# A change to a kernel

A Trainium2 kernel in Tile for eight cores. Each change is traced through the code before it is run; then its result is given, and at the end why.

## The inputs

From the reference program:

~~~python
kernel_name = 'mk_decoder_preln_d1_seqx_r8_5b6403'
~~~

The reference program's inputs, by name, type and shape, before any split over the cores:

~~~text
x: bfloat16 [32, 128, 128]
ctx_1024: bfloat16 [32, 77, 128]
L0_attn_Wq: bfloat16 [128, 128]
L0_attn_bq: bfloat16 [128]
L0_attn_Wk: bfloat16 [128, 128]
L0_attn_bk: bfloat16 [128]
L0_attn_Wv: bfloat16 [128, 128]
L0_attn_bv: bfloat16 [128]
L0_attn_Wp: bfloat16 [128, 128]
L0_attn_bp: bfloat16 [128]
L0_xattn_Wq: bfloat16 [128, 128]
L0_xattn_bq: bfloat16 [128]
L0_xattn_Wk: bfloat16 [128, 128]
L0_xattn_bk: bfloat16 [128]
L0_xattn_Wv: bfloat16 [128, 128]
L0_xattn_bv: bfloat16 [128]
L0_xattn_Wo: bfloat16 [128, 128]
L0_xattn_bo: bfloat16 [128]
L0_ffn_Wg: bfloat16 [128, 8]
L0_ffn_bg: bfloat16 [8]
L0_ffn_W1: bfloat16 [8, 128, 512]
L0_ffn_b1: bfloat16 [8, 512]
L0_ffn_W2: bfloat16 [8, 512, 128]
L0_ffn_b2: bfloat16 [8, 128]
L0_ffn_gamma: bfloat16 [128]
L0_ffn_beta: bfloat16 [128]
~~~

## The kernel

This version passes the check below.

~~~python
import numpy as np
import ml_dtypes
from contextlib import ExitStack
from concourse import bass, mybir
from concourse.libnrt import (
    PhysicalAddress,
    get_dma_mask_from_physical,
    logical_to_physical_core_id,
)
BF = mybir.dt.bfloat16
F32 = mybir.dt.float32
ACT = mybir.ActivationFunctionType
OP = mybir.AluOpType
AX = mybir.AxisListType
ET = mybir.EngineType
SHARD = ("core_a", "core_b", "hbm")
PSUM = bass.MemoryType.PSUM
NK = 77
VW = 56
SC = float(1.0 / np.sqrt(8.0))
def input_shard_spec():
    return {"x": (SHARD, None, None), "ctx_1024": (SHARD, None, None)}
def _consts():
    d = np.arange(128)
    inv = 1.0 / 10000.0 ** (np.arange(0, 8, 2, dtype=np.float32) / 8)
    fr = np.arange(128, dtype=np.float32)[None, :] * inv[(d % 8) // 2][:, None]
    cos = np.cos(fr)
    sin = np.sin(fr) * np.where(d % 2 == 0, -1.0, 1.0)[:, None]
    f32 = np.concatenate([cos, sin], axis=1).astype(np.float32)
    mask = np.zeros((128, 4, 128), np.float32)
    for j in range(4):
        mask[(d % 32) // 8 == j, j, :] = 1.0
    bf = np.concatenate([np.eye(128, dtype=np.float32), mask.reshape(128, 512)], axis=1)
    return f32, bf.astype(ml_dtypes.bfloat16)
def kernel(tc, ins, outs):
    nc = tc.nc
    out = outs[0]
    f32c, bfc = _consts()
    d_f32 = nc.inline_tensor(f32c, name="c_f32")
    d_bf = nc.inline_tensor(bfc, name="c_bf")
    P = lambda s: "L0_" + s
    with ExitStack() as ctx:
        cpool = ctx.enter_context(tc.tile_pool(name="const", bufs=1))
        wk = ctx.enter_context(tc.tile_pool(name="work", bufs=2))
        hp = ctx.enter_context(tc.tile_pool(name="hid", bufs=3))
        ps_s = ctx.enter_context(tc.tile_pool(name="ps_s", bufs=2, space=PSUM))
        ps_m = ctx.enter_context(tc.tile_pool(name="ps_m", bufs=3, space=PSUM))
        ps_w = ctx.enter_context(tc.tile_pool(name="ps_w", bufs=1, space=PSUM))
        ctx.enter_context(tc.manual_schedule())
        def ct(name, shape, dt=BF):
            return cpool.tile(shape, dt, name=name)
        def mps(shape, dt=F32):
            return ps_m.tile(shape, dt, name="mp", tag="mp")
        sp = nc.sync
        xb = ct("xb", [128, 4, 128])
        cb = ct("cb", [128, 640])
        cf = ct("cf", [128, 256], F32)
        ident = cb[:, 0:128]
        mask4 = cb[:, 128:640].rearrange("p (j t) -> p j t", j=4)
        cosT, sinT = cf[:, 0:128], cf[:, 128:256]
        ones = ct("ones", [128, 256])
        nc.vector.memset(ones[:], 1.0)
        nhalf = ct("nhalf", [128, 2], F32)
        nc.vector.memset(nhalf[:], -0.5)
        eps = ct("eps", [128, 1], F32)
        nc.vector.memset(eps[:], 1e-5)
        rows = ct("rows", [128, 10, 128])
        BQ, BK, BQS, BKS, BV, BP, CQ, CK, CV, CO = range(10)
        nc.gpsimd.memset(rows[:], 0.0)
        xv = ins["x"][:, :, :].rearrange("b t d -> t b d")
        sp.dma_start(out=xb[:, 0:2, :], in_=xv[:, 0:2, :])
        sp.dma_start(out=xb[:, 2:4, :], in_=xv[:, 2:4, :])
        sp.dma_start(out=cb[:], in_=d_bf[:, :])
        def loadw(name, key, eng=sp):
            t = ct(name, [128, 128])
            eng.dma_start(out=t[:], in_=ins[P(key)][:, :])
            return t
        def loadrow(i, key, eng=sp):
            eng.dma_start(out=rows[0:1, i, :], in_=ins[P(key)][None, :])
        wq = loadw("wq", "attn_Wq")
        wkk = loadw("wk", "attn_Wk")
        loadrow(BQ, "attn_bq")
        loadrow(BK, "attn_bk")
        sp.dma_start(out=cf[:], in_=d_f32[:, :])
        wv = loadw("wv", "attn_Wv")
        loadrow(BV, "attn_bv")
        cx = ct("cx", [NK, 4, 128])
        sp.dma_start(out=cx[:], in_=ins["ctx_1024"][:, :, :].rearrange("b k d -> k b d"))
        w2r = ct("w2r", [128, 4, 128])
        WK2, WV2, WQ2, WO2 = range(4)
        def loadx(i, key):
            sp.dma_start(out=w2r[:, i, :], in_=ins[P("xattn_" + key)][:, :])
        loadx(WK2, "Wk")
        loadx(WV2, "Wv")
        loadx(WQ2, "Wq")
        loadx(WO2, "Wo")
        loadrow(CK, "xattn_bk")
        loadrow(CV, "xattn_bv")
        wp = loadw("wp", "attn_Wp")
        loadrow(BP, "attn_bp")
        loadrow(CQ, "xattn_bq")
        loadrow(CO, "xattn_bo")
        xp = ct("xp", [128, 2, 2, 128])
        for p in range(2):
            sp.dma_start(
                out=xp[:, p],
                in_=ins["x"][2 * p : 2 * p + 2, :, :].flatten().rearrange("(t i d) -> t i d", i=2, d=128),
            )
        w1 = ct("w1", [128, 8, 512])
        wl = ct("wl", [128, 8, 512])
        wg = ct("wg", [128, 8])
        wgl = ct("wgl", [128, 8])
        w2 = ct("w2", [128, 8, 4, 128])
        b2 = ct("b2", [128, 2, 128])
        gam = ct("gam", [128, 128])
        bet = ct("bet", [128, 128])
        nc.gpsimd.memset(b2[:], 0.0)
        W1 = ins[P("ffn_W1")]
        sp.dma_start(out=wg[0:127, :], in_=ins[P("ffn_Wg")][0:127, :])
        sp.dma_start(out=wg[127:128, :], in_=ins[P("ffn_bg")][None, :])
        sp.dma_start(out=wgl[:], in_=ins[P("ffn_Wg")][127:128, :].to_broadcast([128, 8]))
        sp.dma_start(out=w1[0:127, :, :], in_=W1[:, 0:127, :].rearrange("e d h -> d e h"))
        sp.dma_start(out=w1[127:128, :, :], in_=ins[P("ffn_b1")][:, :].unsqueeze(0))
        sp.dma_start(
            out=wl[:], in_=W1[:, 127:128, :].rearrange("e o h -> o e h").to_broadcast([128, 8, 512])
        )
        sp.dma_start(
            out=w2[:], in_=ins[P("ffn_W2")][:, :, :].rearrange("e (c p) d -> p e c d", p=128)
        )
        for b in range(2):
            sp.dma_start(out=b2[8 * b : 8 * b + 8, b, :], in_=ins[P("ffn_b2")][:, :])
        sp.dma_start(out=gam[:], in_=ins[P("ffn_gamma")][None, :].to_broadcast([128, 128]))
        sp.dma_start(out=bet[:], in_=ins[P("ffn_beta")][None, :].to_broadcast([128, 128]))
        onesp = ct("onesp", [128, VW])
        nc.gpsimd.memset(onesp[:], 0.0)
        nc.gpsimd.memset(onesp[:, 24:32], 1.0)
        va = [ct(f"va{p}", [128, 2, 16, VW]) for p in range(2)]
        vx = ct("vx", [NK, 4, 16, VW])
        for p in range(2):
            nc.vector.memset(va[p][:], 0.0)
        xhb = [ct(f"xhb{p}", [128, 2, 128]) for p in range(2)]
        cbb = [ct(f"cbb{p}", [128, 128]) for p in range(2)]
        every = [ct(f"every{p}", [128, 8, 2, 128]) for p in range(2)]
        wsw = ct("wsw", [128, 2, 128])
        def swap(copy, dst, src):
            o = dst.rearrange("p (c s) -> p c s", s=2)
            v = src.rearrange("p (c s) -> p c s", s=2)
            copy(out=o[:, :, 0], in_=v[:, :, 1])
            copy(out=o[:, :, 1], in_=v[:, :, 0])
        def ln_moments(srcs):
            n = len(srcs)
            st = wk.tile([128, n, 6], F32, name="st", tag=f"st{n}")
            mv = wk.tile([128, n, 2], F32, name="mv", tag=f"mv{n}", bufs=4)
            for i, src in enumerate(srcs):
                nc.vector.bn_stats(out=st[:, i, :], in_=src)
            for i in range(n):
                nc.vector.bn_aggr(out=mv[:, i, :], in_=st[:, i, :])
            return mv
        def ln_stats(srcs):
            n = len(srcs)
            mv = ln_moments(srcs)
            ve = wk.tile([128, n], F32, name="ve", tag=f"ve{n}")
            nc.vector.tensor_scalar(
                out=ve[:].unsqueeze(2), in0=mv[:, :, 1:2], scalar1=1e-5, scalar2=None, op0=OP.add
            )
            rs = wk.tile([128, n], F32, name="rs", tag=f"rs{n}", bufs=4)
            nc.gpsimd.tensor_tensor(out=rs[:], in0=ve[:], in1=nhalf[:, 0:n], op=OP.pow)
            return mv, rs
        def ln_apply(dst, src, mv, rs, i=0):
            nc.vector.tensor_scalar(
                out=dst,
                in0=src,
                scalar1=mv[:, i, 0:1],
                scalar2=rs[:, i : i + 1],
                op0=OP.subtract,
                op1=OP.mult,
            )
        flat = lambda t: t.rearrange("p b t -> p (b t)")
        pself = [[ct(f"ps{b}{h}", [128, 8, 128]) for h in range(2)] for b in range(4)]
        pcross = [[ct(f"pc{b}{h}", [NK, 8, 128]) for h in range(2)] for b in range(4)]
        xhT = [ct(f"xhT{p}", [128, 2, 128]) for p in range(2)]
        comb = [ct(f"comb{p}", [128, 2, 8], F32) for p in range(2)]
        acc = [ct(f"acc{p}", [128, 2, 128], F32) for p in range(2)]
        xbt = [ct(f"xbt{p}", [128, 2, 128], F32) for p in range(2)]
        xh = [ct(f"xh{p}", [128, 2, 128], F32) for p in range(2)]
        q2m = [ct(f"q2m{b}", [128, 4, 128]) for b in range(4)]
        xn = [ct(f"xn{p}", [128, 2, 128]) for p in range(2)]
        xt = [ct(f"xt{p}", [128, 2, 128]) for p in range(2)]
        n2 = [ct(f"n2{b}", [128, 128]) for b in range(4)]
        t2 = [ct(f"t2{b}", [128, 128]) for b in range(4)]
        qk = [ct(f"qk{p}", [128, 2, 256]) for p in range(2)]
        qm = [ct(f"qm{p}", [128, 2, 4, 128]) for p in range(2)]
        def ln1(p):
            src = [xb[:, 2 * p + b, :] for b in range(2)]
            mv = ln_moments(src)
            lv = wk.tile([128, 2], F32, name="lv", tag="lv")
            nc.scalar.activation(out=lv[:].unsqueeze(2), in_=mv[:, :, 1:2], func=ACT.Ln, bias=eps[:])
            rs = wk.tile([128, 2], F32, name="rs", tag="rs2", bufs=4)
            nc.scalar.activation(out=rs[:], in_=lv[:], func=ACT.Exp, scale=-0.5)
            sts1[p] = src, mv, rs
        def ln1_apply(p):
            src, mv, rs = sts1[p]
            for b in range(2):
                ln_apply(xn[p][:, b, :], src[b], mv, rs, b)
        def tr1(p):
            pt = mps([128, 2, 128], BF)
            for b in range(2):
                nc.tensor.transpose(pt[:, b, :], xn[p][:, b, :], ident)
            nc.scalar.copy(out=xt[p][:], in_=pt[:])
        def proj(p):
            if p == 0:
                pq = ps_s.tile([128, 4, 256], F32, name="pq", tag="s")
                qs = [pq[:, i, :] for i in range(4)]
                halves = [pq[:, 0:2, :], pq[:, 2:4, :]]
            else:
                halves = [mps([128, 2, 256]) for _ in range(2)]
                qs = [h[:, i, :] for h in halves for i in range(2)]
            for i, (w, r) in enumerate(
                ((wq[:], BQ), (wkk[:], BK), (wsw[:, 0, :], BQS), (wsw[:, 1, :], BKS))
            ):
                nc.tensor.matmul(qs[i], rows[:, r, :], ones[:], start=True, stop=False)
                nc.tensor.matmul(qs[i], w, flat(xt[p][:]), start=False, stop=True)
            return halves
        def rope(p, pq, bs):
            n = len(bs)
            sl = slice(128 * bs[0], 128 * bs[-1] + 128)
            ta = wk.tile([128, 2, n, 128], BF, name="ta", tag=f"ta{n}")
            tb = wk.tile([128, 2, n, 128], BF, name="tb", tag=f"tb{n}")
            for t, i, cs in ((ta, 0, cosT), (tb, 1, sinT)):
                nc.vector.tensor_tensor(
                    out=t[:],
                    in0=pq[i][:, :, sl].rearrange("p i (b t) -> p i b t", b=n),
                    in1=cs.unsqueeze(1).unsqueeze(1).to_broadcast([128, 2, n, 128]),
                    op=OP.mult,
                )
            nc.vector.tensor_tensor(
                out=qk[p][:, :, sl], in0=ta[:].rearrange("p i b t -> p i (b t)"),
                in1=tb[:].rearrange("p i b t -> p i (b t)"), op=OP.add,
            )
            for b in bs:
                nc.vector.tensor_tensor(
                    out=qm[p][:, b],
                    in0=qk[p][:, 0:1, 128 * b : 128 * b + 128].to_broadcast([128, 4, 128]),
                    in1=mask4,
                    op=OP.mult,
                )
        def vself(p):
            pv = mps([128, 2, 128])
            for b in range(2):
                nc.tensor.matmul(pv[:, b, :], ones[:, 0:128], rows[:, BV, :], start=True, stop=False)
                nc.tensor.matmul(pv[:, b, :], xt[p][:, b, :], wv[:], start=False, stop=True)
            for b in range(2):
                nc.scalar.copy(out=va[p][:, b, :, 24:32], in_=pv[:, b, :].rearrange("p (h d) -> p h d", d=8))
        stile = {}
        def smm(i, hf):
            b = i % 4
            if i < 4:
                p, r = divmod(b, 2)
                n, keys, q = 128, qk[p][:, 1, 128 * r : 128 * r + 128], qm[p][:, r]
            else:
                n, keys, q = NK, kx[:, b, :], q2m[b][:]
            s = ps_s.tile([128, 2, 512], F32, name="s", tag="s")
            for gg in range(2):
                g = 2 * hf + gg
                nc.tensor.matmul(
                    s[0:n, gg, :],
                    keys[32 * g : 32 * g + 32, :],
                    q[32 * g : 32 * g + 32, :, :].rearrange("p j t -> p (j t)"),
                    start=True,
                    stop=True,
                )
            stile[i, hf] = (s, n)
        def sexp(i, hf):
            s, n = stile.pop((i, hf))
            nc.scalar.activation(
                out=(pself if i < 4 else pcross)[i % 4][hf][:].rearrange("p h t -> p (h t)"),
                in_=s[0:n].rearrange("p a t -> p (a t)"),
                func=ACT.Exp,
                scale=SC,
            )
        def values(n, probs, vals):
            po = mps([128, 2, 128])
            for nd in range(2):
                for j in range(4):
                    for g in range(4):
                        h = 4 * g + j
                        lo = 24 - 8 * j
                        v = vals[:, h, lo : lo + 32] if nd == 0 else onesp[0:n, lo : lo + 32]
                        nc.tensor.matmul(
                            po[32 * g : 32 * g + 32, nd, :],
                            v,
                            probs[h // 8][:, h % 8, :],
                            start=j == 0,
                            stop=j == 3,
                        )
            return po
        ots = [ct(f"ots{p}", [128, 2, 128]) for p in range(2)]
        otc = [ct(f"otc{p}", [128, 2, 128]) for p in range(2)]
        sts = [None] * 8
        sts1 = {}
        po = {}
        def pv(i):
            b = i % 4
            if i < 4:
                po[i] = values(128, pself[b], va[b // 2][:, b % 2])
            else:
                po[i] = values(NK, pcross[b], vx[:, b])
        def norm_ln(i):
            lds[i] = wk.tile([128, 128], F32, name="ld", tag="ld")
            nc.scalar.activation(out=lds[i][:], in_=po[i][:, 1], func=ACT.Ln)
        def norm_exp(i):
            p, r = divmod(i % 4, 2)
            rc = ct(f"rc{i}", [128, 128], F32)
            nc.scalar.activation(out=rc[:], in_=lds.pop(i)[:], func=ACT.Exp, scale=-1.0)
            ot = (ots if i < 4 else otc)[p]
            nc.vector.tensor_tensor(out=ot[:, r, :], in0=po.pop(i)[:, 0], in1=rc[:], op=OP.mult)
        def x1(i):
            p, r = divmod(i, 2)
            x = xps[i] = mps([128, 128])
            nc.tensor.matmul(x[:], ident, xb[:, i, :], start=True, stop=False)
            nc.tensor.matmul(x[:], ones[:, 0:128], rows[:, BP, :], start=False, stop=False)
            nc.tensor.matmul(x[:], ots[p][:, r, :], wp[:], start=False, stop=True)
            sts[i] = ln_stats([x[:]])
        def x2(p):
            if p == 0:
                x = xps[4] = mps([128, 2, 128])
            else:
                x = xps[5] = ps_w.tile([128, 2, 128], F32, name="x2", tag="wps")
            for i in range(2):
                nc.tensor.matmul(x[:, i, :], ident, xp[:, p, i, :], start=True, stop=False)
                for bias in (BP, CO):
                    nc.tensor.matmul(x[:, i, :], ones[:, 0:128], rows[:, bias, :], start=False, stop=False)
                for o, w in ((ots[p], wp[:]), (otc[p], w2t[:, WO2, :])):
                    nc.tensor.matmul(
                        x[:, i, :], flat(o[:])[:, i::2], w, start=False, stop=w is not wp and o is otc[p]
                    )
            sts[4 + p] = ln_stats([x[:, i, :] for i in range(2)])
        def tr2(i):
            pts[i] = mps([128, 128], BF)
            nc.tensor.transpose(pts[i][:], n2[i][:], ident)
        def ap3(p):
            for i in range(2):
                ln_apply(xhb[p][:, i, 0:127], xps[4 + p][:, i, 0:127], *sts[4 + p], i)
        def tr3(p):
            pts[4 + p] = mps([128, 2, 128], BF)
            for i in range(2):
                nc.tensor.transpose(pts[4 + p][:, i, :], xhb[p][:, i, :], ident)
        def evac2(i):
            nc.scalar.copy(out=t2[i][:], in_=pts.pop(i)[:])
        def evac3(p):
            nc.scalar.copy(out=xhT[p][:], in_=pts.pop(4 + p)[:])
        def rest(p):
            x = xps[4 + p]
            for i in range(2):
                ln_apply(xh[p][:, i, :], x[:, i, :], *sts[4 + p], i)
            nc.vector.tensor_tensor(
                out=xbt[p][:], in0=x[:], in1=bet[:].unsqueeze(1).to_broadcast([128, 2, 128]), op=OP.add
            )
        lds = {}
        xps = {}
        pts = {}
        pqs = {}
        def q2(i):
            pqs[i] = mps([128, 1, 128])
            nc.tensor.matmul(pqs[i][:, 0, :], rows[:, CQ, :], ones[:, 0:128], start=True, stop=False)
            nc.tensor.matmul(pqs[i][:, 0, :], w2t[:, WQ2, :], t2[i][:], start=False, stop=True)
        def mask2(i):
            nc.vector.tensor_tensor(
                out=q2m[i][:], in0=pqs.pop(i)[:].to_broadcast([128, 4, 128]), in1=mask4, op=OP.mult
            )
        gts = {}
        def gate_c(p):
            pl = mps([128, 2, 8])
            for b in range(2):
                nc.tensor.matmul(pl[:, b, :], xhT[p][:, b, :], wg[:], start=True, stop=True)
            lg = wk.tile([128, 2, 8], F32, name="lg", tag="lg")
            nc.vector.tensor_copy(out=lg[:], in_=pl[:])
            mx = wk.tile([128, 2, 8], F32, name="mx", tag="mx")
            for b in range(2):
                nc.vector.max(out=mx[:, b, :], in_=lg[:, b, :])
            sm = wk.tile([128, 2, 1], F32, name="sm", tag="sm")
            nc.vector.tensor_tensor(out=sm[:], in0=mx[:, :, 0:1], in1=mx[:, :, 1:2], op=OP.add)
            lc = wk.tile([128, 2, 8], F32, name="lc", tag="lc")
            nc.vector.scalar_tensor_tensor(
                out=lc[:], in0=sm[:].to_broadcast([128, 2, 8]), scalar=-0.5, in1=lg[:], op0=OP.mult, op1=OP.add
            )
            sel = wk.tile([128, 2, 8], F32, name="sel", tag="sel")
            nc.vector.tensor_tensor(
                out=sel[:], in0=lg[:], in1=mx[:, :, 1:2].to_broadcast([128, 2, 8]), op=OP.is_ge
            )
            gts[p] = lc, sel
        def gate_t(p):
            lc, sel = gts.pop(p)
            th = wk.tile([128, 2, 8], F32, name="th", tag="th")
            nc.scalar.activation(out=th[:], in_=lc[:], func=ACT.Tanh)
            nc.vector.scalar_tensor_tensor(
                out=th[:], in0=th[:], scalar=1.0, in1=sel[:], op0=OP.add, op1=OP.mult
            )
            nc.vector.tensor_scalar(out=comb[p][:], in0=th[:], scalar1=0.5, scalar2=None, op0=OP.mult)
            nc.vector.tensor_copy(
                out=cbb[p][:, 0:16], in_=comb[p][:].rearrange("p b e -> p (b e)")
            )
        def gate_b(p):
            pt = mps([128, 128], BF)
            nc.tensor.transpose(pt[:], cbb[p][:], ident)
            cT = wk.tile([128, 128], BF, name="cT", tag="cT")
            nc.vector.tensor_copy(out=cT[:], in_=pt[:])
            gts[p] = cT
        def gate_d(p):
            cT = gts.pop(p)
            pb = mps([128, 2, 128])
            nc.tensor.matmul(flat(pb[:]), cT[:], flat(b2[:]), start=True, stop=True)
            nc.vector.tensor_tensor(out=acc[p][:], in0=pb[:], in1=xh[p][:], op=OP.add)
        hts = {}
        pys = {}
        def up(p, e):
            s = ps_s.tile([128, 4, 256], F32, name="hs", tag="s")
            for c in range(4):
                nc.tensor.matmul(
                    s[:, c, :], w1[:, e, c * 128 : (c + 1) * 128], flat(xhT[p][:]), start=True, stop=True
                )
            hT = hp.tile([128, 4, 256], BF, name="hT", tag="hT")
            nc.scalar.activation(
                out=hT[:].rearrange("p c t -> p (c t)"),
                in_=s[:].rearrange("p c t -> p (c t)"),
                func=ACT.Gelu,
            )
            hts[p, e] = hT
        def down(p, e):
            hT = hts.pop((p, e))
            py = mps([128, 2, 128])
            for b in range(2):
                for c in range(4):
                    nc.tensor.matmul(
                        py[:, b, :],
                        hT[:, c, 128 * b : 128 * b + 128],
                        w2[:, e, c, :],
                        start=c == 0,
                        stop=c == 3,
                    )
            pys[p, e] = py
        def addto(p, e):
            py = pys.pop((p, e))
            for b in range(2):
                nc.vector.scalar_tensor_tensor(
                    out=acc[p][:, b, :],
                    in0=py[:, b, :],
                    scalar=comb[p][:, b, e : e + 1],
                    in1=acc[p][:, b, :],
                    op0=OP.mult,
                    op1=OP.add,
                )
        mine = [ct(f"mine{p}", [128, 2, 128]) for p in range(2)]
        def finish(p):
            mv, rs = ln_stats([acc[p][:, b, :] for b in range(2)])
            z = wk.tile([128, 2, 128], F32, name="z", tag="z")
            for b in range(2):
                nc.vector.scalar_tensor_tensor(
                    out=z[:, b, :], in0=acc[p][:, b, :], scalar=mv[:, b, 0:1], in1=gam[:],
                    op0=OP.subtract, op1=OP.mult,
                )
            for b in range(2):
                nc.vector.scalar_tensor_tensor(
                    out=mine[p][:, b, :], in0=z[:, b, :], scalar=rs[:, b : b + 1], in1=xbt[p][:, b, :],
                    op0=OP.mult, op1=OP.add,
                )
        def send(p, cc):
            ev = every[p][:]
            for arm in tc.SwitchCoreId([ET.Pool]):
                rank = arm.logical % 8
                node = arm.node_id_4
                base = arm.logical - rank
                phys = [logical_to_physical_core_id(base + r, node, trn_type="TRN2") for r in range(8)]
                if rank == 0:
                    n = sum(bin(get_dma_mask_from_physical(phys[r], phys[0])).count("1") for r in range(1, 8))
                    if p == 0:
                        cc.wait_entry_barrier(synchronizes=[every[0][:], every[1][:]])
                    nc.gpsimd.tensor_copy(out=ev[:, 0], in_=mine[p][:])
                    cc.wait_inc(cc.sems[p], n, acquire=[ev])
                else:
                    pa = PhysicalAddress.from_phys(phys[0], node_id=node)
                    cc.remote_dma(
                        ev[:, rank],
                        mine[p][:],
                        remote_sem=cc.sems[p],
                        pid=pa.pnc,
                        routing_id=pa.rid,
                        dma_engine_mask=get_dma_mask_from_physical(phys[rank], phys[0]),
                    )
        def store(p):
            ov = out[:, :, :].flatten().rearrange("(r q t k) -> q t r k", r=8, q=2, t=128)
            nc.sync.dma_start(out=ov[p], in_=every[p][:].rearrange("t r i d -> t r (i d)"))
        def w1sub(e):
            nc.gpsimd.tensor_tensor(out=w1[0:127, e], in0=w1[0:127, e], in1=wl[0:127, e], op=OP.subtract)
        wps = ps_w.tile([128, 512], F32, name="wps", tag="wps")
        def warm(n, rhs=None):
            rhs = cb[:, 0:512] if rhs is None else rhs
            for _ in range(n):
                nc.tensor.matmul(wps[:, 0 : rhs.shape[-1]], ones[:, 0:128], rhs, start=True, stop=True)
        nc.scalar.preload_act_table_set("natural_log_exp_and_others")
        warm(18, ones[:])
        ln1(0)
        ln1(1)
        ln1_apply(0)
        swap(nc.scalar.copy, wsw[:, 0, :], wq[:])
        swap(nc.scalar.copy, wsw[:, 1, :], wkk[:])
        swap(nc.gpsimd.tensor_copy, rows[:, BQS, :], rows[:, BQ, :])
        swap(nc.gpsimd.tensor_copy, rows[:, BKS, :], rows[:, BK, :])
        tr1(0)
        ln1_apply(1)
        warm(1)
        pq0 = proj(0)
        nc.gpsimd.memset(vx[:], 0.0)
        for p in range(2):
            nc.gpsimd.memset(xhb[p][:, :, 127:128], 1.0)
            nc.gpsimd.memset(cbb[p][:], 0.0)
        rope(0, pq0, [0])
        tr1(1)
        vself(0)
        pq1 = proj(1)
        rope(0, pq0, [1])
        smm(0, 0)
        sexp(0, 0)
        rope(1, pq1, [0, 1])
        warm(2)
        smm(0, 1)
        sexp(0, 1)
        vself(1)
        smm(1, 0)
        warm(2)
        w2t = ct("w2t", [128, 4, 128])
        cxt = ct("cxt", [128, 4, NK])
        def ctx_t():
            ptw = mps([128, 4, 128], BF)
            for i in range(4):
                nc.tensor.transpose(ptw[:, i, :], w2r[:, i, :], ident)
            nc.scalar.copy(out=w2t[:], in_=ptw[:])
            ptc = mps([128, 4, 80], BF)
            for b in range(4):
                nc.tensor.transpose(ptc[:, b, 0:NK], cx[:, b, :], ident[0:NK, 0:NK])
            nc.vector.tensor_copy(out=cxt[:], in_=ptc[:, :, 0:NK])
        kx = ct("kx", [128, 4, NK])
        def ctx_k():
            pk = mps([128, 4, NK])
            nc.tensor.matmul(
                pk[:], rows[:, CK, :], ones[:, 0:NK].unsqueeze(1).to_broadcast([128, 4, NK]), start=True, stop=False
            )
            nc.tensor.matmul(pk[:], w2t[:, WK2, :], cxt[:], start=False, stop=True)
            nc.vector.tensor_copy(out=kx[:], in_=pk[:])
        def ctx_v():
            pv = mps([NK, 4, 128])
            for b in range(4):
                nc.tensor.matmul(pv[:, b, :], ones[:, 0:NK], rows[:, CV, :], start=True, stop=False)
                nc.tensor.matmul(pv[:, b, :], cxt[:, b, :], w2t[:, WV2, :], start=False, stop=True)
            nc.scalar.copy(out=vx[:, :, :, 24:32], in_=pv[:].rearrange("p b (h d) -> p b h d", d=8))
        for i in range(1, 9):
            pv(i - 1)
            if 3 <= i <= 6:
                q2(i - 3)
                mask2(i - 3)
            if 2 <= i <= 5:
                ln_apply(n2[i - 2][:], xps[i - 2][:], *sts[i - 2])
            if i < 8:
                smm(i, 1)
                sexp(i, 0)
            norm_ln(i - 1)
            norm_exp(i - 1)
            if i < 8:
                sexp(i, 1)
            if i < 7:
                smm(i + 1, 0)
            if i <= 4:
                x1(i - 1)
            if 2 <= i <= 5:
                tr2(i - 2)
                evac2(i - 2)
            if i == 7:
                x2(0)
            if i == 1:
                ctx_t()
            if i == 2:
                ctx_k()
                ctx_v()
            if i in (1, 3, 4, 7):
                warm(2)
            if i in (5, 6):
                warm(3)
            if i == 2:
                nc.gpsimd.tensor_tensor(out=wg[0:127], in0=wg[0:127], in1=wgl[0:127], op=OP.subtract)
            if 2 <= i < 7:
                w1sub(i - 2)
        nc.scalar.preload_act_table_set("gelu_and_others")
        ap3(0)
        tr3(0)
        evac3(0)
        warm(1)
        gate_c(0)
        gate_t(0)
        up(0, 0)
        up(0, 1)
        x2(1)
        for e in range(5, 8):
            w1sub(e)
        rest(0)
        gate_b(0)
        up(0, 2)
        down(0, 0)
        gate_d(0)
        up(0, 3)
        addto(0, 0)
        down(0, 1)
        addto(0, 1)
        ap3(1)
        rest(1)
        up(0, 4)
        for p in range(2):
            nc.gpsimd.memset(every[p][:], 0.0)
        down(0, 2)
        addto(0, 2)
        seq = [(0, e) for e in range(8)] + [(1, e) for e in range(8)]
        with tc.collective(
            replica_groups=[list(range(8))], shared_outs=[every[0][:], every[1][:]], sems=2
        ) as cc:
            for i in range(3, 16):
                if i + 2 < 16:
                    up(*seq[i + 2])
                down(*seq[i])
                addto(*seq[i])
                if i == 3:
                    tr3(1)
                    evac3(1)
                if i == 4:
                    gate_c(1)
                if i == 5:
                    gate_t(1)
                if i == 6:
                    gate_b(1)
                if i == 7:
                    gate_d(1)
                if i == 7:
                    finish(0)
                if i == 8:
                    send(0, cc)
                    store(0)
            finish(1)
            send(1, cc)
        store(1)
~~~

## The check

Each version is built for the chip and then run in the instruction-level simulator with its race detector on. The run must end, and the outputs must be finite and agree with the reference within bounds. A version can fail by a data race, a semaphore race, a deadlock, NaN or inf, wrong values, a read of memory that it has not written, or a refusal by the build. The simulator fills memory that was never written with NaN and refuses most reads of bytes that still belong to an earlier tile. Tile gives a tile its slot at its first write; tiles of one tag take their slots in the order in which the code first writes them, while other ready work may be reordered; a deadlock over slots is found when the kernel is built.

## Change 1, to the kernel above

~~~diff
--- before.py
+++ after.py
@@ -134,10 +134,10 @@
         onesp = ct("onesp", [128, VW])
         nc.gpsimd.memset(onesp[:], 0.0)
         nc.gpsimd.memset(onesp[:, 24:32], 1.0)
-        va = [ct(f"va{p}", [128, 2, 16, VW]) for p in range(2)]
+        va = ct("va", [128, 4, 16, VW])
         vx = ct("vx", [NK, 4, 16, VW])
         for p in range(2):
-            nc.vector.memset(va[p][:], 0.0)
+            nc.vector.memset(va[:, 2 * p : 2 * p + 2], 0.0)
         xhb = [ct(f"xhb{p}", [128, 2, 128]) for p in range(2)]
         cbb = [ct(f"cbb{p}", [128, 128]) for p in range(2)]
         every = [ct(f"every{p}", [128, 8, 2, 128]) for p in range(2)]
@@ -188,8 +188,8 @@
         xt = [ct(f"xt{p}", [128, 2, 128]) for p in range(2)]
         n2 = [ct(f"n2{b}", [128, 128]) for b in range(4)]
         t2 = [ct(f"t2{b}", [128, 128]) for b in range(4)]
-        qk = [ct(f"qk{p}", [128, 2, 256]) for p in range(2)]
-        qm = [ct(f"qm{p}", [128, 2, 4, 128]) for p in range(2)]
+        qk = ct("qk", [128, 2, 512])
+        qm = ct("qm", [128, 4, 4, 128])
         def ln1(p):
             src = [xb[:, 2 * p + b, :] for b in range(2)]
             mv = ln_moments(src)
@@ -234,13 +234,13 @@
                     op=OP.mult,
                 )
             nc.vector.tensor_tensor(
-                out=qk[p][:, :, sl], in0=ta[:].rearrange("p i b t -> p i (b t)"),
+                out=qk[:, :, 256 * p + sl.start : 256 * p + sl.stop], in0=ta[:].rearrange("p i b t -> p i (b t)"),
                 in1=tb[:].rearrange("p i b t -> p i (b t)"), op=OP.add,
             )
             for b in bs:
                 nc.vector.tensor_tensor(
-                    out=qm[p][:, b],
-                    in0=qk[p][:, 0:1, 128 * b : 128 * b + 128].to_broadcast([128, 4, 128]),
+                    out=qm[:, 2 * p + b],
+                    in0=qk[:, 0:1, 256 * p + 128 * b : 256 * p + 128 * b + 128].to_broadcast([128, 4, 128]),
                     in1=mask4,
                     op=OP.mult,
                 )
@@ -250,13 +250,12 @@
                 nc.tensor.matmul(pv[:, b, :], ones[:, 0:128], rows[:, BV, :], start=True, stop=False)
                 nc.tensor.matmul(pv[:, b, :], xt[p][:, b, :], wv[:], start=False, stop=True)
             for b in range(2):
-                nc.scalar.copy(out=va[p][:, b, :, 24:32], in_=pv[:, b, :].rearrange("p (h d) -> p h d", d=8))
+                nc.scalar.copy(out=va[:, 2 * p + b, :, 24:32], in_=pv[:, b, :].rearrange("p (h d) -> p h d", d=8))
         stile = {}
         def smm(i, hf):
             b = i % 4
             if i < 4:
-                p, r = divmod(b, 2)
-                n, keys, q = 128, qk[p][:, 1, 128 * r : 128 * r + 128], qm[p][:, r]
+                n, keys, q = 128, qk[:, 1, 128 * b : 128 * b + 128], qm[:, b]
             else:
                 n, keys, q = NK, kx[:, b, :], q2m[b][:]
             s = ps_s.tile([128, 2, 512], F32, name="s", tag="s")
@@ -278,9 +277,9 @@
                 func=ACT.Exp,
                 scale=SC,
             )
-        def values(n, probs, vals):
+        def values(n, probs, vals, nds=2):
             po = mps([128, 2, 128])
-            for nd in range(2):
+            for nd in range(nds):
                 for j in range(4):
                     for g in range(4):
                         h = 4 * g + j
@@ -294,32 +293,34 @@
                             stop=j == 3,
                         )
             return po
-        ots = [ct(f"ots{p}", [128, 2, 128]) for p in range(2)]
-        otc = [ct(f"otc{p}", [128, 2, 128]) for p in range(2)]
+        ots = ct("ots", [128, 4, 128])
+        otc = ct("otc", [128, 4, 128])
         sts = [None] * 8
         sts1 = {}
         po = {}
         def pv(i):
             b = i % 4
             if i < 4:
-                po[i] = values(128, pself[b], va[b // 2][:, b % 2])
+                po[i] = values(128, pself[b], va[:, b])
             else:
                 po[i] = values(NK, pcross[b], vx[:, b])
+        span = ct("span", [128, 2, 8], F32)
         def norm_ln(i):
             lds[i] = wk.tile([128, 128], F32, name="ld", tag="ld")
             nc.scalar.activation(out=lds[i][:], in_=po[i][:, 1], func=ACT.Ln)
         def norm_exp(i):
-            p, r = divmod(i % 4, 2)
-            rc = ct(f"rc{i}", [128, 128], F32)
+            rc = wk.tile([128, 128], F32, name="rc", tag="rc")
             nc.scalar.activation(out=rc[:], in_=lds.pop(i)[:], func=ACT.Exp, scale=-1.0)
-            ot = (ots if i < 4 else otc)[p]
-            nc.vector.tensor_tensor(out=ot[:, r, :], in0=po.pop(i)[:, 0], in1=rc[:], op=OP.mult)
+            ot = ots if i < 4 else otc
+            o = po.pop(i)
+            nc.vector.tensor_tensor(out=ot[:, i % 4, :], in0=o[:, 0], in1=rc[:], op=OP.mult)
+            for k, op in ((0, OP.max), (1, OP.min)):
+                nc.vector.tensor_reduce(out=span[:, k, i : i + 1], in_=o[:, 1], axis=AX.X, op=op)
         def x1(i):
-            p, r = divmod(i, 2)
             x = xps[i] = mps([128, 128])
             nc.tensor.matmul(x[:], ident, xb[:, i, :], start=True, stop=False)
             nc.tensor.matmul(x[:], ones[:, 0:128], rows[:, BP, :], start=False, stop=False)
-            nc.tensor.matmul(x[:], ots[p][:, r, :], wp[:], start=False, stop=True)
+            nc.tensor.matmul(x[:], ots[:, i, :], wp[:], start=False, stop=True)
             sts[i] = ln_stats([x[:]])
         def x2(p):
             if p == 0:
@@ -330,9 +331,9 @@
                 nc.tensor.matmul(x[:, i, :], ident, xp[:, p, i, :], start=True, stop=False)
                 for bias in (BP, CO):
                     nc.tensor.matmul(x[:, i, :], ones[:, 0:128], rows[:, bias, :], start=False, stop=False)
-                for o, w in ((ots[p], wp[:]), (otc[p], w2t[:, WO2, :])):
+                for o, w in ((ots, wp[:]), (otc, w2t[:, WO2, :])):
                     nc.tensor.matmul(
-                        x[:, i, :], flat(o[:])[:, i::2], w, start=False, stop=w is not wp and o is otc[p]
+                        x[:, i, :], flat(o[:, 2 * p : 2 * p + 2])[:, i::2], w, start=False, stop=o is otc
                     )
             sts[4 + p] = ln_stats([x[:, i, :] for i in range(2)])
         def tr2(i):
@@ -413,13 +414,14 @@
             nc.vector.tensor_tensor(out=acc[p][:], in0=pb[:], in1=xh[p][:], op=OP.add)
         hts = {}
         pys = {}
-        def up(p, e):
+        def up(p, e, hT=None):
             s = ps_s.tile([128, 4, 256], F32, name="hs", tag="s")
             for c in range(4):
                 nc.tensor.matmul(
                     s[:, c, :], w1[:, e, c * 128 : (c + 1) * 128], flat(xhT[p][:]), start=True, stop=True
                 )
-            hT = hp.tile([128, 4, 256], BF, name="hT", tag="hT")
+            if hT is None:
+                hT = hp.tile([128, 4, 256], BF, name="hT", tag="hT")
             nc.scalar.activation(
                 out=hT[:].rearrange("p c t -> p (c t)"),
                 in_=s[:].rearrange("p c t -> p (c t)"),
@@ -497,6 +499,80 @@
             rhs = cb[:, 0:512] if rhs is None else rhs
             for _ in range(n):
                 nc.tensor.matmul(wps[:, 0 : rhs.shape[-1]], ones[:, 0:128], rhs, start=True, stop=True)
+        LIM = 1e17
+        within = ct("within", [128, 2, 8])
+        flag = ct("flag", [1, 1], mybir.dt.int32)
+        def guard_cmp():
+            for k, lim, op in ((0, LIM, OP.is_le), (1, 1.0 / LIM, OP.is_ge)):
+                nc.gpsimd.tensor_scalar(
+                    out=within[:, k], in0=span[:, k], scalar1=lim, scalar2=None, op0=op
+                )
+        def guard_flag():
+            pf = mps([1, 16])
+            nc.tensor.matmul(
+                pf[:], ones[:, 0:1], within[:].rearrange("p a b -> p (a b)"), start=True, stop=True
+            )
+            least = wk.tile([1, 1], F32, name="least", tag="least")
+            nc.vector.tensor_reduce(out=least[:], in_=pf[:], axis=AX.X, op=OP.min)
+            nc.vector.tensor_scalar(out=flag[:], in0=least[:], scalar1=127.5, scalar2=None, op0=OP.is_lt)
+        gq = ct("gq", [128, 128])
+        gkm = ct("gkm", [128, 4, 128])
+        gv = ct("gv", [128, 16, VW])
+        gx = ct("gx", [128, 128])
+        gd = ct("gd", [128, 2, 4, 128], F32)
+        gp = ct("gp", [128, 2, 4, 128])
+        def safe_attention(n, q, k, v, probs, o):
+            nc.vector.tensor_copy(out=gv[0:n], in_=v)
+            nc.vector.tensor_tensor(
+                out=gkm[:, :, 0:n], in0=k.to_broadcast([128, 4, n]), in1=mask4[:, :, 0:n], op=OP.mult
+            )
+            for hf in range(2):
+                s = ps_s.tile([128, 2, 512], F32, name="gs", tag="s")
+                for gg in range(2):
+                    g = 2 * hf + gg
+                    nc.tensor.matmul(
+                        s[:, gg, 0 : 4 * n],
+                        q[32 * g : 32 * g + 32, :],
+                        gkm[32 * g : 32 * g + 32, :, 0:n],
+                        start=True,
+                        stop=True,
+                    )
+                sv = s[:, :, 0 : 4 * n].rearrange("p a (j t) -> p a j t", j=4)
+                mx = wk.tile([128, 2, 4, 1], F32, name="gm", tag="gm")
+                nc.vector.tensor_reduce(out=mx[:, :, :, 0], in_=sv, axis=AX.X, op=OP.max)
+                nc.vector.tensor_tensor(
+                    out=gd[:, :, :, 0:n], in0=sv, in1=mx[:].to_broadcast([128, 2, 4, n]), op=OP.subtract
+                )
+                nc.scalar.activation(out=gd[:, :, :, 0:n], in_=gd[:, :, :, 0:n], func=ACT.Exp, scale=SC)
+                den = wk.tile([128, 2, 4, 1], F32, name="gn", tag="gn")
+                nc.vector.tensor_reduce(out=den[:, :, :, 0], in_=gd[:, :, :, 0:n], axis=AX.X, op=OP.add)
+                nc.vector.reciprocal(out=den[:], in_=den[:])
+                nc.vector.tensor_tensor(
+                    out=gp[:, :, :, 0:n], in0=gd[:, :, :, 0:n], in1=den[:].to_broadcast([128, 2, 4, n]), op=OP.mult
+                )
+                pt = mps([128, 8, 128], BF)
+                for h in range(8):
+                    nc.tensor.transpose(pt[0:n, h, :], gp[:, h // 4, h % 4, 0:n], ident)
+                nc.scalar.copy(out=probs[hf][:], in_=pt[0:n])
+            po = values(n, probs, gv[0:n], 1)
+            nc.vector.tensor_copy(out=o, in_=po[:, 0:1])
+        def safe_batch(b):
+            at = bass.ds(b * 128, 128)
+            one = bass.ds(b, 1)
+            nc.vector.tensor_copy(out=gq[:], in_=qk[:, 0, at])
+            nc.vector.tensor_copy(out=gx[:], in_=xb[:, one, :])
+            safe_attention(128, gq[:], qk[:, 1:2, at], va[:, one], pself[0], ots[:, one, :])
+            nc.vector.tensor_copy(out=gq[:], in_=ots[:, one, :])
+            x = mps([128, 128])
+            nc.tensor.matmul(x[:], ident, gx[:], start=True, stop=False)
+            nc.tensor.matmul(x[:], ones[:, 0:128], rows[:, BP, :], start=False, stop=False)
+            nc.tensor.matmul(x[:], gq[:], wp[:], start=False, stop=True)
+            ln_apply(n2[0][:], x[:], *ln_stats([x[:]]))
+            tr2(0)
+            evac2(0)
+            q2(0)
+            nc.vector.tensor_copy(out=gq[:], in_=pqs.pop(0)[:, 0, :])
+            safe_attention(NK, gq[:], kx[:, one, :], vx[:, one], pcross[0], otc[:, one, :])
         nc.scalar.preload_act_table_set("natural_log_exp_and_others")
         warm(18, ones[:])
         ln1(0)
@@ -590,6 +666,7 @@
             if 2 <= i < 7:
                 w1sub(i - 2)
         nc.scalar.preload_act_table_set("gelu_and_others")
+        guard_cmp()
         ap3(0)
         tr3(0)
         evac3(0)
@@ -598,10 +675,24 @@
         gate_t(0)
         up(0, 0)
         up(0, 1)
+        guard_flag()
+        rest(0)
+        unsafe = nc.values_load(flag[0:1, 0:1], min_val=0, max_val=1)
+        with tc.If(unsafe != 0):
+            with tc.For_i(0, 4, 1) as b:
+                safe_batch(b)
+            x2(0)
+            ap3(0)
+            tr3(0)
+            evac3(0)
+            gate_c(0)
+            gate_t(0)
+            rest(0)
+            up(0, 0, hts[0, 0])
+            up(0, 1, hts[0, 1])
         x2(1)
         for e in range(5, 8):
             w1sub(e)
-        rest(0)
         gate_b(0)
         up(0, 2)
         down(0, 0)
~~~

### Trace

**Step 1. The diff by hunk.**
- `va`: two const tiles become one `[128, 4, 16, VW]`; the memset goes in two slices.
- `qk`, `qm`: merged into `[128, 2, 512]` and `[128, 4, 4, 128]`; `rope` and `smm` are re-indexed.
- `vself`: writes `va[:, 2 * p + b, :, 24:32]`.
- `values`: gains `nds`.
- `ots`, `otc`: merged to `[128, 4, 128]`; `pv`, `x1` and `x2` are re-indexed.
- `norm_exp`: `rc` moves to `wk` (bufs 2); two reduces of `o[:, 1]` into `span`.
- `up`: optional `hT`.
- New `within`, `flag`, `guard_cmp`, `guard_flag`, `gq` to `gp`, `safe_attention`, `safe_batch`.
- Tail: `guard_cmp()` before `ap3(0)`; `rest(0)` moves ahead of `x2(1)`; `values_load`, `tc.If`, and `For_i` are new.

**Step 2. Merged indices.** For `rope(0, pq0, [0])`, sl is 0:128, so the write goes to columns 0:128. For `[1]` it is 128:256. For `rope(1, pq1, [0, 1])` sl is 0:256, and the write is to 256:512. `smm(b)` reads `128 * b : 128 * b + 128`: batch 0 gets 0:128, batch 2 gets 256:384, batch 3 gets 384:512. `qm[:, 2 * p + b]` matches `qm[:, b]`. `va[:, 2 * p + b]` matches `va[:, b]`, and the two memset slices cover rows 0:2 and 2:4 before the copies into 24:32. Every element read has a writer under the new name.

**Step 3. x2.** Does `stop=o is otc` fall on the last matmul? The inner loop runs ots, then otc, so yes. `flat(o[:, 2 * p : 2 * p + 2])` gives 256 columns and `i::2` takes 128, the same selection as before. For p=1 the rows are 2 and 3, which `norm_exp(2)`, `(3)`, `(6)` and `(7)` write through `i % 4`.

**Step 4. The reduces and slots.** `o[:, 1]` is one PSUM input of `[128, 128]`, and the output is a float32 column of SBUF. VectorE may read PSUM, and one PSUM input per instruction is within the Trainium skill's PSUM rule. ScalarE's Ln reads the same bank earlier. The reduces come after the multiply, whose `rc` depends on that Ln. The po slot is held for two more VectorE instructions. Can tag `mp` with three slots block? At i=3, `pv(2)` takes one slot while `xps[1]` is live; `q2(0)` takes the third and `mask2(0)` frees it. `ln_apply` frees `xps[1]`, the reduces free po, and `x1(2)` then takes a slot. No reduce waits on a later tile, so nothing closes a cycle. `rc` in two slots is read by one multiply each.

**Step 5. Guard values.** `span` has columns 0..7 in both rows k; `norm_exp` runs for i=0..7, so all 16 columns are written before `guard_cmp`. GpSimd reads and writes SBUF only there. The matmul sums `within` over 128 partitions: `ones[:, 0:1]` gives one output row of 16. When everything is inside, each sum is 128, `least` is 128, and 128 < 127.5 is 0. The sums are exact in float32. `flag` is int32, 0 or 1, inside the declared bounds. Are the denominators inside [1e-17, 1e17] on the inputs? The printed lines do not give the values; ordinary normalised inputs give scores of small size and sums near 128 or 77, so the branch is expected untaken. Both branches are followed below.

**Step 6. Order of the tail.** `rest(0)` now runs before `x2(1)`; it needs `xps[4]`, `sts[4]` and `bet`, all written earlier. It frees `xps[4]`. At the If, `pts[4]`, `pl` and `pf` have last readers placed before it, so the three `mp` slots are not held by anything after it. Both `s` slots are freed by the gelus of `up(0, 0)` and `up(0, 1)`. `hts` holds two of three `hT` slots, and the branch writes into those same tiles through the `hT` argument, with `down` reading them after the If. `wps` is untouched inside.

**Step 7. Tiles crossing the If.** Inside, `x2(0)` rebinds `xps[4]` and `sts[4]`; is either read afterwards? After the If come `x2(1)`, `gate_b(0)`, `down`, `gate_d`, `addto`: they read `cbb[0]`, `xh[0]`, `comb[0]` and `hts`. None reads the rebound tiles. `gts[0]` is set by the inner `gate_c` and popped by the inner `gate_t`. So whichever branch runs, later reads meet bytes already written before the If.

**Step 8. The body, shapes and rules.** `s[:, gg, 0 : 4 * n]` is 512 or 308 float32 in one bank; row tiles g=2hf and 2hf+1 go to different banks, avoiding the collision the Trainium skill describes in "PSUM — Partial Sum Buffer" for row tiles. `pt [128, 8, 128]` in bfloat16 is 2048 bytes, one bank. `sv` is a single PSUM input beside `mx` in SBUF. `den` is accumulated in float32. Each transpose is `[128, n]` to `[n, 128]`. `values(..., 1)` writes only `po[:, 0]`, and only that is read.

Softmax: `gkm` masks K by head, giving scores by query with keys on the free axis; max, exp, sum and divide follow along keys. This equals the earlier attention.

Rank differences: `gv[0:n]` is `[n, 16, 56]` while `v` is `va[:, one]`, `[128, 1, 16, 56]`; `gx[:]` against `xb[:, one, :]`; the matmul output `[128, 4n]` against a three-dimensional moving operand. Would the builder refuse a size-1 dimension of difference? Element counts agree, and the printed lines do not show the builder's check. This remains open. The passing code does not settle it.

**Step 9. Dynamic offsets.** `bass.ds(b, 1)` and `bass.ds(b * 128, 128)` appear only on VectorE operands; every matmul operand is static because `gq`, `gx`, `gv` and `gkm` are copies. With b=3 the last column is 512 and the last row is 3, in bounds. The address is a multiple of the element size for every b. Dim 0 steps partitions alone.

**Step 10. Activation tables.** The branch uses Exp after a gelu preload, then Tanh and Gelu again. The Trainium skill's ScalarE page says a pass puts loads before activations needing one, placed per block. How the manual preload combines with it inside an If is not printed.

**Step 11. Space.** Removed: eight `rc` of 512 bytes. Added: about 9.5 KiB of guard tiles and 1 KiB of `rc`. The large tiles sum to around 130 KiB against about 208 KiB, so the margin is wide.

**Step 12. Weighing.** Data flow outside the branch is the old one re-indexed, and `span` adds only ordered readers. The riskiest new access is the `flag` read steering all engines; the line closing it is `nc.vector.tensor_scalar(out=flag[:]...)` ahead of `values_load`, a tracked write and read. The residual danger is a build refusal, over rank differences in `safe_batch` or a loop nested in an If under a manual schedule. No printed line makes that certain. The forecast is a pass, with a refusal as the main alternative.

Verdict before the run: it passes the check (chance of passing: 68 in 100).

### Result

The version passed the check.

## Why change 1 passed

A near version read memory that it had not written, or went out of bounds:

~~~text
concourse.bass_interp.WorkerFailure: Worker process crashed during simulation: 1 (exit code 1), 2 (exit code 1), 3 (exit code 1), 4 (exit code 1), 5 (exit code 1), 6 (exit code 1), 7 (exit code 1), 8 (exit code 1)
Worker 1 raised RuntimeError: Attempt to read data for psum tensor mp_1124 (id: 68) accessed memory that's potentially conflicting with
- mp_907 (line 53, id: 50)
(The other workers' errors are in this exception's `raised`, and on stderr.)
~~~

From that version to this one:

~~~diff
--- before.py
+++ after.py
@@ -677,4 +677,5 @@
         up(0, 1)
         guard_flag()
+        rest(0)
         unsafe = nc.values_load(flag[0:1, 0:1], min_val=0, max_val=1)
         with tc.If(unsafe != 0):
@@ -687,4 +688,5 @@
             gate_c(0)
             gate_t(0)
+            rest(0)
             up(0, 0, hts[0, 0])
             up(0, 1, hts[0, 1])
@@ -692,5 +694,4 @@
         for e in range(5, 8):
             w1sub(e)
-        rest(0)
         gate_b(0)
         up(0, 2)
~~~

The change could most easily have broken at PSUM tiles crossing `tc.If(unsafe != 0)`. Inside it, `x2(0)` runs `x = xps[4] = mps([128, 2, 128])`, so when the code is traced `xps[4]` and `sts[4]` name the branch's tiles, whichever way the branch goes at run time.

In the near version the only `rest(0)` stood after the If. It therefore read the inner tiles, which an untaken branch never writes. The message reports a read of psum tensor `mp_1124` conflicting with `mp_907`. Likely `mp_1124` is the inner `xps[4]`, and `mp_907` an earlier tile of tag `mp` still holding those bytes. The message names neither the calls nor the branch's direction.

This version runs `rest(0)` before `values_load`, on the outer tile, and again inside the branch, on the inner one. Both write `xh[0]` and `xbt[0]`, const tiles already written before the If. After it, `gate_d(0)` reads `xh[0]` and `finish(0)` reads `xbt[0]`; neither reads `xps[4]` or `sts[4]`, and no tile allocated inside is read outside. The deciding rule, that bytes still belonging to an earlier tile may not be read, comes from the message and the stated check.

On a chip. No chip run of this version is shown, and a pass in the simulator leaves that open.

The trace in hindsight. Step 7 decided it: the rebound `xps[4]` and `sts[4]` have no reader after the If. It leaves out `finish(0)`, which reads `xbt[0]`, also written before the If. Step 9 slips in calling the last column 512: with b=3 the columns are 384 to 511, and 512 is the exclusive end, so the access is still in bounds. Step 12 put the largest risk on the `flag` read, whereas the near version failed on the tile crossing that step 7 had closed.

Step 5's untaken branch is a guess about the inputs; the near message fits it without proving it. Steps 8 and 10 rested on builder behaviour that is not printed. The pass settles that the build accepts the rank differences and the loop inside the If. The branch's numerical result is not shown by any run.

To carry over. When a conditional block re-runs helpers that rebind Python names to newly allocated pool tiles, check every later use of those names: a read after the block must reach a tile written on both paths.
